# A change to a kernel

A Trainium2 kernel in Tile for eight cores. Each change is traced through the code before it is run; then its result is given, and at the end why.

## The inputs

From the reference program:

~~~python
kernel_name = 'mk_audio_tower_d1_tok_audfeat512_r4_466a31'
~~~

The reference program's inputs, by name, type and shape, before any split over the cores:

~~~text
x: bfloat16 [8, 750, 128]
L0_tok_W1: bfloat16 [128, 512]
L0_tok_b1: bfloat16 [512]
L0_tok_W2: bfloat16 [512, 512]
L0_tok_b2: bfloat16 [512]
L0_tok_W3: bfloat16 [512, 1]
L0_tok_b3: bfloat16 [1]
L0_attn_norm_w: bfloat16 [1, 1, 128]
L0_attn_w_qkv: bfloat16 [128, 1536]
L0_attn_mem_kv: bfloat16 [2, 8, 64, 8]
L0_attn_w_out: bfloat16 [512, 128]
L0_attn_b_out: bfloat16 [128]
L0_attn_out_norm_w: bfloat16 [1, 1, 128]
L0_ffn_switch_w: bfloat16 [16, 128]
L0_ffn_switch_b: bfloat16 [16]
L0_ffn_expert_w: bfloat16 [16, 128, 128]
L0_ffn_expert_b: bfloat16 [16, 128]
~~~

## The kernel

This version passes the check below. Parts that the changes do not touch are left out, as marked.

~~~python
import numpy as np
import ml_dtypes
import concourse.bass as bass
import concourse.tile as tile
from concourse import mybir
from concourse.libnrt import PhysicalAddress, get_dma_mask_from_physical, logical_to_physical_core_id
F32 = mybir.dt.float32
BF16 = mybir.dt.bfloat16
AF = mybir.ActivationFunctionType
OP = mybir.AluOpType
AX = mybir.AxisListType
T, C, H, G, E = 750, 128, 512, 375, 16
NJ, NI, P = 6, 3, 125
CAP = 225.0
LN2 = float(np.log(2.0))
ALL = ("core_a", "core_b", "hbm")
ENG = 8
FOLD = 5
def _to_rank0(arm):
    dst = logical_to_physical_core_id(arm.logical - arm.logical % 8, arm.node_id_4, trn_type="TRN2")
    free = get_dma_mask_from_physical(arm.pa.phys, dst)
    engines = [e for e in range(16) if free >> e & 1][-ENG:]
    assert len(engines) == ENG and dst // 8 == arm.pa.phys // 8
    return PhysicalAddress.from_phys(dst), sum(1 << e for e in engines)
def input_shard_spec():
    return {"x": (ALL, None, None)}
def _consts():
    bf = ml_dtypes.bfloat16
    k = np.arange(128)
    ident = np.eye(128)
    tstrict = (k[:, None] < k[None, :]).astype(np.float64)
    tincl = (k[:, None] <= k[None, :]).astype(np.float64)
    e8t = np.stack([(2 * m + k[:, None] // 64 == np.arange(8)[None, :]) for m in range(4)], axis=1).reshape(128, 32)
    e8 = np.zeros((128, 512))
    e8[0:8] = np.arange(512)[None, :] // 64 == np.arange(8)[:, None]
    ones = np.ones((128, 128))
    rev = np.broadcast_to(np.concatenate([15.0 - np.arange(E), 3.0 - np.arange(E) // 4]), (128, 2 * E))
    tok = FOLD * (k % (P // FOLD)) + k // (P // FOLD)
    tperm = (tok[:, None] < tok[None, :]).astype(np.float64)
    cb = np.concatenate([tstrict, tincl, ones, ones / 128.0, 8.0 * e8t, e8, rev, -ident, tperm], axis=1).astype(bf)
    r = np.arange(8)
    before = (r[None, :, None] < r[:, None, None]) * np.ones((1, 1, 128))
    return ident.astype(bf), cb, before.astype(np.float32).reshape(64, 128)
def kernel(tc, ins, outs):
    nc = tc.nc
    x = ins["x"]
    out = outs[0]
    idn, cbn, befn = _consts()
    id_d = nc.inline_tensor(idn, name="cid")
    cb_d = nc.inline_tensor(cbn, name="cbf")
    bef_d = nc.inline_tensor(befn, name="cbef")
    ET = mybir.EngineType
    order = {ET.PE, ET.Activation, ET.DVE, ET.SP}
    with tc.sbuf_pool(name="const", bufs=1) as cp, tc.sbuf_pool(name="work", bufs=1) as wp, tc.manual_schedule(engines=order):
        def sb(shape, dt, name):
            return wp.tile(shape, dt, name=name)
        nc.scalar.preload_act_table_set("gelu_and_others")
        xs = cp.tile([P, NJ, C], BF16, name="xs")
        nc.sync.dma_start(out=xs[:], in_=x[0].rearrange("(p j) c -> p j c", j=NJ))
        identt = cp.tile([128, 128], BF16, name="identt")
        nc.scalar.dma_start(out=identt[:], in_=id_d[:])
        ident = identt[:]
        w1 = cp.tile([C, H], BF16, name="w1")
        nc.sync.dma_start(out=w1[:], in_=ins["L0_tok_W1"][:])
        b1r = cp.tile([4, 128], BF16, name="b1r")
        nc.scalar.dma_start(out=b1r[:], in_=ins["L0_tok_b1"].rearrange("(a b) -> a b", a=4))
        w2 = cp.tile([128, 4, H], BF16, name="w2")
        w2v = ins["L0_tok_W2"].rearrange("(k p) n -> p k n", p=128)
        nc.sync.dma_start(out=w2[:, 0:2], in_=w2v[:, 0:2])
        smA = cp.tile([8, 128], BF16, name="smA")
        nc.scalar.dma_start(out=smA[0:4], in_=ins["L0_tok_b2"].rearrange("(a b) -> a b", a=4))
        nc.sync.dma_start(out=smA[4:8], in_=ins["L0_tok_W3"].rearrange("(a b) o -> a (b o)", a=4))
        nc.sync.dma_start(out=w2[:, 2:4], in_=w2v[:, 2:4])
        warm = sb([128, 512], BF16, "warm")
        nc.vector.memset(warm[:], 0.0)
        xsh = cp.tile([P, 1, C], BF16, name="xsh")
        nc.vector.memset(xsh[:], 0.0)
        nc.gpsimd.dma_start(out=xsh[0:P - 1], in_=x[0, NJ:].rearrange("(p j) c -> p j c", j=NJ)[:, 0:1])
        cb = cp.tile([128, cbn.shape[1]], BF16, name="cb")
        nc.sync.dma_start(out=cb[:], in_=cb_d[:])
        smB = cp.tile([17, 128], BF16, name="smB")
        nc.gpsimd.dma_start(out=smB[0:1], in_=ins["L0_attn_norm_w"][0])
        nc.gpsimd.dma_start(out=smB[1:17], in_=ins["L0_ffn_switch_w"][:])
        b3 = cp.tile([P, 1], BF16, name="b3")
        nc.gpsimd.dma_start(out=b3[:], in_=ins["L0_tok_b3"].rearrange("(a o) -> a o", a=1).broadcast_to([P, 1]))
        wqkv = cp.tile([C, 1536], BF16, name="wqkv")
        nc.sync.dma_start(out=wqkv[:], in_=ins["L0_attn_w_qkv"][:])
        mem = cp.tile([128, 2, 4, 8], BF16, name="mem")
        nc.gpsimd.dma_start(out=mem[:], in_=ins["L0_attn_mem_kv"].rearrange("t (m h) c n -> (h c) t m n", h=2))
        wout = cp.tile([128, 4, C], BF16, name="wout")
        nc.sync.dma_start(out=wout[:], in_=ins["L0_attn_w_out"].rearrange("(m p) o -> p m o", p=128))
        wob = cp.tile([128, C], BF16, name="wob")
        nc.gpsimd.dma_start(out=wob[:], in_=ins["L0_attn_out_norm_w"][0].broadcast_to([128, C]))
        bout = cp.tile([128, C], BF16, name="bout")
        sbias = cp.tile([128, E], BF16, name="sbias")
        eb = cp.tile([128, C], BF16, name="eb")
        for t in (bout, sbias, eb):
            nc.vector.memset(t[:], 0.0)
        nc.gpsimd.dma_start(out=bout[0:1], in_=ins["L0_attn_b_out"].rearrange("(a o) -> a o", a=1))
        nc.gpsimd.dma_start(out=sbias[0:1], in_=ins["L0_ffn_switch_b"].rearrange("(a o) -> a o", a=1))
        nc.gpsimd.dma_start(out=eb[0:E], in_=ins["L0_ffn_expert_b"][:])
        ew = cp.tile([128, E, C], BF16, name="ew")
        nc.sync.dma_start(out=ew[:], in_=ins["L0_ffn_expert_w"].rearrange("e f d -> f e d"))
        pid = nc.sync.partition_id()
        bef = cp.tile([128, 128], F32, name="bef")
        nc.vector.memset(bef[:], 0.0)
        nc.sync.dma_start(out=bef[0:8], in_=bef_d[bass.ds(pid * 8, 8), :])
        tstr = cb[:, 0:128]
        tinc = cb[:, 128:256]
        ones = cb[:, 256:384]
        ones128 = cb[:, 384:512]
        e8t = cb[:, 512:544].rearrange("p (m h) -> p m h", m=4)
        e8 = cb[:, 544:1056]
        rev2 = cb[0:P, 1056:1088].rearrange("p (a e) -> p a e", a=2)
        rev = cb[0:P, 1056:1072]
        nident = cb[:, 1088:1216]
        tperm = cb[:, 1216:1344]
        ngv = sb([P, G], F32, "ngv")
        nc.gpsimd.iota(ngv[:], pattern=[[-P, NI], [-1, FOLD], [-FOLD, P // FOLD]], base=0, channel_multiplier=0, allow_small_or_imprecise_dtypes=True)
        tstr_f = sb([P, P], F32, "tstr_f")
        ones375_f = sb([P, P], F32, "ones375_f")
        nc.gpsimd.memset(ones375_f[:], 1.0 / 375.0)
        nc.gpsimd.tensor_copy(out=tstr_f[:], in_=tstr[0:P, 0:P])
        hb3 = sb([P, 1], F32, "hb3")
        nc.gpsimd.tensor_scalar(out=hb3[:], in0=b3[:], scalar1=0.5, scalar2=None, op0=OP.mult)
        eps5 = sb([P, 1], F32, "eps5")
        nc.gpsimd.memset(eps5[:], 1e-5)
        onej = sb([P, NJ], F32, "onej")
        nc.gpsimd.memset(onej[:], 1.0)
        xn = sb([128, 384], BF16, "xn")
        nc.gpsimd.memset(xn[:], 0.0)
        mvp = sb([128, 4, 128], BF16, "mvp")
        nc.gpsimd.memset(mvp[:], 0.0)
        nc.gpsimd.tensor_copy(out=mvp[:, :, 119:127], in_=mem[:, 1])
        bd = sb([128, 4, 128], BF16, "bd")
        nc.gpsimd.memset(bd[:], 0.0)
        nqT = sb([128, G], BF16, "nqT")
        nc.gpsimd.memset(nqT[:], 0.0)
        rqA = sb([128, G], BF16, "rqA")
        nc.gpsimd.memset(rqA[:], 0.0)
        rqB = sb([128, G], BF16, "rqB")
        nc.gpsimd.memset(rqB[:], 0.0)
        every = [sb([P // FOLD, 8, FOLD, C], BF16, "every%d" % i) for i in range(NI)]
        ekT = sb([128, 4, 384], BF16, "ekT")
        nc.gpsimd.memset(ekT[:], 0.0)
        bow = sb([128, C], BF16, "bow")
        nc.gpsimd.tensor_tensor(out=bow[:], in0=bout[:], in1=wob[:], op=OP.mult)
        call = sb([128, E], F32, "call")
        nc.gpsimd.memset(call[:], 0.0)
        ohT = sb([128, NI, 128], BF16, "ohT")
        nc.gpsimd.memset(ohT[:], 0.0)
        xT = sb([C, NJ, P], BF16, "xT")
        b1T = sb([128, 4], F32, "b1T")
        b2T = sb([128, 4], F32, "b2T")
        w3T = sb([128, 4], BF16, "w3T")
        swT = sb([128, 16], BF16, "swT")
        nw = sb([128, 1], F32, "nw")
        h1 = sb([128, 4, 2, G], BF16, "h1")
        h2 = sb([128, 4, 2, G], BF16, "h2")
        xneg = sb([P, C], BF16, "xneg")
        xc = sb([P, NJ + 1, C], BF16, "xc")
        xcneg = sb([P, NJ, C], BF16, "xcneg")
        ewT = sb([128, E, C], BF16, "ewT")
        mu = sb([P, NJ], F32, "mu")
        mu7 = sb([P, 1], F32, "mu7")
        wq2 = sb([C, 1536], BF16, "wq2")
        h2v = h2[:].rearrange("h k s q -> h k (s q)")
        th = sb([P, NJ], F32, "th")
        with tc.psum_pool(name="ps1", bufs=1, reuse_waits="tile") as pp:
            wps = pp.tile([128, 2, 512], F32, name="wps", tag="l1", bufs=3)
            def fill(n, w=512):
                for _ in range(n):
                    nc.tensor.matmul(wps[:, 0, 0:w], lhsT=warm[:, 0:128], rhs=warm[:, 0:w], start=True, stop=True)
            fill(5)
            xps = [pp.tile([C, 3, 128], BF16, name="xps%d" % s, tag="sm", bufs=2) for s in range(2)]
            for j in range(NJ):
                nc.tensor.transpose(xps[j // 3][:, j % 3, 0:P], xs[:, j, :], ident[0:P, 0:P])
            nc.vector.tensor_copy(out=xT[:, 0:3], in_=xps[0][:, :, 0:P])
            nc.scalar.copy(out=xT[:, 3:6], in_=xps[1][:, :, 0:P])
            fill(1, 256)
            xTf = xT[:].rearrange("c j p -> c (j p)")
            hps_ = {}
            def l1(m):
                hp = pp.tile([128, 2, 512], F32, name="hp", tag="l1", bufs=3)
                for s in range(2):
                    if m == 0 and s == 1:
                        sps = pp.tile([128, 8], BF16, name="sps", tag="sm", bufs=2)
                        nc.tensor.transpose(sps[:, 0:4], b1r[:], ident[0:4, 0:4])
                        nc.vector.tensor_copy(out=b1T[:], in_=sps[:, 0:4])
                    nc.tensor.matmul(hp[:, s, 0:G], lhsT=w1[:, m * 128:(m + 1) * 128], rhs=xTf[:, s * G:(s + 1) * G], start=True, stop=True)
                nc.scalar.activation(out=h1[:, m], in_=hp[:, :, 0:G], func=AF.Gelu, bias=b1T[:, m:m + 1])
            def l2(m, ks):
                if m not in hps_:
                    hps_[m] = pp.tile([128, 2, 512], F32, name="hq%d" % m, tag="l1", bufs=3)
                for k in ks:
                    for s in range(2):
                        nc.tensor.matmul(hps_[m][:, s, 0:G], lhsT=w2[:, k, m * 128:(m + 1) * 128], rhs=h1[:, k, s], start=(k == 0), stop=(k == 3))
            def g2(m):
                nc.scalar.activation(out=h2[:, m], in_=hps_[m][:, :, 0:G], func=AF.Gelu, bias=b2T[:, m:m + 1])
            l1(0)
            l1(1)
            spt = pp.tile([128, 8], BF16, name="spt", tag="sm", bufs=2)
            nc.tensor.transpose(spt[:], smA[:], ident[0:8, 0:8])
            nc.vector.tensor_copy(out=b2T[:], in_=spt[:, 0:4])
            nc.vector.tensor_copy(out=w3T[:], in_=spt[:, 4:8])
            nc.vector.tensor_reduce(out=mu[:], in_=xs[:], axis=AX.X, op=OP.add)
            nc.vector.tensor_scalar(out=mu[:], in0=mu[:], scalar1=1.0 / C, scalar2=None, op0=OP.mult)
            for j in range(NJ):
                nc.vector.tensor_scalar(out=xc[:, j], in0=xs[:, j], scalar1=mu[:, j:j + 1], scalar2=None, op0=OP.subtract)
            nc.vector.tensor_reduce(out=mu7[:], in_=xsh[:], axis=AX.X, op=OP.add)
            nc.vector.tensor_scalar(out=mu7[:], in0=mu7[:], scalar1=1.0 / C, scalar2=None, op0=OP.mult)
            nc.vector.tensor_scalar(out=xc[:, NJ], in0=xsh[:, 0], scalar1=mu7[:], scalar2=None, op0=OP.subtract)
            nc.vector.tensor_scalar(out=xcneg[:], in0=xc[:, 1:], scalar1=-1.0, scalar2=None, op0=OP.mult)
            nc.vector.tensor_scalar(out=xneg[:], in0=xsh[:, 0], scalar1=-1.0, scalar2=None, op0=OP.mult)
            l1(2)
            l1(3)
            l2(0, [0, 1, 2])
            spb = pp.tile([128, 32], BF16, name="spb", tag="sm", bufs=2)
            l2(1, [0, 1])
            l2(0, [3])
            g2(0)
            l2(1, [2, 3])
            g2(1)
            l2(2, [0, 1, 2, 3])
            g2(2)
            nc.tensor.transpose(spb[:, 0:17], smB[:], ident[0:17, 0:17])
            nc.vector.tensor_copy(out=swT[:], in_=spb[:, 1:17])
            nc.vector.tensor_copy(out=nw[:], in_=spb[:, 0:1])
            nc.vector.tensor_scalar(out=wq2[:], in0=wqkv[:], scalar1=nw[:], scalar2=None, op0=OP.mult)
            l2(3, [0, 1, 2, 3])
            g2(3)
            lp = pp.tile([P, NJ], F32, name="lp", tag="l1", bufs=3)
            def logit(k):
                for j in range(NJ):
                    nc.tensor.matmul(lp[:, j:j + 1], lhsT=h2v[:, k, j * P:(j + 1) * P], rhs=w3T[:, k:k + 1],
                                     start=(k == 0 and j == 0), stop=(k == 3), skip_group_check=True)
            logit(0)
            logit(1)
            logit(2)
            logit(3)
            nc.scalar.activation(out=th[:], in_=lp[:], func=AF.Tanh, bias=hb3[:], scale=0.5)
            nc.scalar.preload_act_table_set("natural_log_exp_and_others")
        pfx = sb([P, NJ], F32, "pfx")
        cs = sb([P, NJ], F32, "cs")
        rt = sb([P, 1], F32, "rt")
        fb = sb([P, NJ, G], BF16, "fb")
        fd = sb([P, NJ, G], BF16, "fd")
        hn = sb([P, NI, C], F32, "hn")
        sq = sb([128, G], BF16, "sq")
# ... lines 250 to 262 left out
        with tc.psum_pool(name="ps2", bufs=1, reuse_waits="tile") as pp:
            def bank(b, shape, dt=F32, name="t"):
                return pp.tile(shape, dt, name=name, tag="b%d" % b)
            def fill2(b, n):
                ft = bank(b, [128, 512], name="ft")
                for _ in range(n):
                    nc.tensor.matmul(ft[:], lhsT=warm[:, 0:128], rhs=warm[:], start=True, stop=True)
            tps8 = [bank(b, [128, 8, C], BF16, name="etp%d" % b) for b in (6, 7)]
            def etr(h):
                for q in range(8):
                    nc.tensor.transpose(tps8[h][:, q], ew[:, h * 8 + q], ident)
            def eev(h):
                nc.vector.tensor_copy(out=ewT[:, h * 8:h * 8 + 8], in_=tps8[h][:])
            fill2(5, 3)
            nc.vector.tensor_tensor_scan(out=pfx[:], data0=onej[:], data1=th[:], initial=0.0, op0=OP.add, op1=OP.add)
            tot = bank(2, [P, 2], name="tot")
            op_ = bank(4, [P, 2], name="op_")
            nc.tensor.matmul(tot[:, 0:1], lhsT=ones375_f[:], rhs=pfx[:, NJ - 1:NJ], start=True, stop=True)
            nc.tensor.matmul(op_[:, 0:1], lhsT=tstr_f[:], rhs=pfx[:, NJ - 1:NJ], start=True, stop=True)
            etr(0)
            fill2(5, 1)
            etr(1)
            nc.vector.reciprocal(out=rt[:], in_=tot[:, 0:1])
            nc.vector.tensor_scalar(out=cs[:], in0=pfx[:], scalar1=op_[:, 0:1], scalar2=rt[:], op0=OP.add, op1=OP.mult)
            hps = bank(3, [128, 512], name="hps")
            ffs = {}
            for j in (0, 2, 4):
                ffs[j] = sb([P, G], BF16, "ff%d" % j)
                nc.scalar.activation(out=ffs[j][:], in_=ngv[:], func=AF.Relu, bias=cs[:, j:j + 1])
            for n, j in enumerate((1, 0, 3, 2, 5, 4)):
                if j % 2:
                    ff = sb([P, G], BF16, "ff%d" % j)
                    nc.vector.tensor_scalar(out=ff[:], in0=ngv[:], scalar1=cs[:, j:j + 1], scalar2=1.0, op0=OP.add, op1=OP.min)
                    nc.vector.tensor_scalar(out=fb[:, j], in0=ff[:], scalar1=0.0, scalar2=None, op0=OP.max)
                else:
                    nc.vector.tensor_scalar(out=fb[:, j], in0=ffs[j][:], scalar1=1.0, scalar2=None, op0=OP.min)
                if j in (0, 2):
                    nc.gpsimd.tensor_tensor(out=fd[:, j + 1], in0=fb[:, j + 1], in1=fb[:, j], op=OP.subtract)
                nc.tensor.matmul(hps[:, 0:G], lhsT=xc[:, j], rhs=fb[:, j], start=(n == 0), stop=False)
                nc.tensor.matmul(hps[:, 0:G], lhsT=xcneg[:, j], rhs=fb[:, j], start=False, stop=(n == NJ - 1))
            hnp = bank(5, [P, 512], name="hnp")
            vps = [bank((4, 6, 7)[i], [128, 128], name="vps%d" % i) for i in range(NI)]
            nc.scalar.copy(out=ewT[:, 0:8], in_=tps8[0][:])
            eev(1)
            for j in (2, 4, 5):
                nc.vector.tensor_tensor(out=fd[:, j], in0=fb[:, j], in1=fb[:, j - 1], op=OP.subtract)
            nats = []
            vt2 = bank(2, [128, 512], name="vt2")
            for m in range(4):
                nc.tensor.matmul(vt2[:, m * 128:(m + 1) * 128], lhsT=mvp[:, m], rhs=ident, start=(m == 0), stop=False, skip_group_check=True)
            for f, j, r in ((fb, 0, xs[:, 0]), (fb, 5, xneg[:]), (fd, 1, xs[:, 1]), (fd, 3, xs[:, 3]), (fd, 2, xs[:, 2]), (fd, 4, xs[:, 4]), (fd, 5, xs[:, 5])):
                for i in range(NI):
                    nats.append((hnp[:, i * 128:(i + 1) * 128], f[:, j, i * P:(i + 1) * P], r))
            def nat(n):
                for _ in range(n):
                    st, sp = len(nats) == 21, len(nats) <= 3
                    o, l, r = nats.pop(0)
                    nc.tensor.matmul(o, lhsT=l, rhs=r, start=st, stop=sp, skip_group_check=True)
            def ln_sq(i):
                c = slice(i * P, (i + 1) * P)
                nc.scalar.activation(out=sq[:, c], in_=hps[:, c], func=AF.Square)
                nc.tensor.matmul(vps[i][:, 0:P], lhsT=ones128, rhs=sq[:, c], start=True, stop=True)
            def ln_ln(i):
                c = slice(i * P, (i + 1) * P)
                nc.scalar.activation(out=lnv[:, c], in_=vps[i][:, 0:P], func=AF.Ln, scale=float(2.0 ** 40))
            def ln_rs(i):
                c = slice(i * P, (i + 1) * P)
                nc.scalar.activation(out=rs[:, c], in_=lnv[:, c], func=AF.Exp, scale=-0.5, bias=20.0 * LN2)
                nc.vector.scalar_tensor_tensor(out=xn[:, c], in0=rs[:, c], scalar=float(np.sqrt(128e29)), in1=hps[:, c], op0=OP.min, op1=OP.mult)
            qts = []
            def qnat(i):
                qt = bank((0, 1, 4)[i], [P, 512], name="qt%d" % i)
                nc.tensor.matmul(qt[:], lhsT=xn[:, i * P:(i + 1) * P], rhs=wq2[:, 0:512], start=True, stop=True)
                qts.append(qt)
            def qmax(i):
                nc.vector.tensor_reduce(out=negq[:, i], in_=qts[i][:].rearrange("p (h d) -> p h d", h=8), axis=AX.X, op=OP.max, negate=True)
            vts = [bank((7, 6)[t], [128, 512], name="vt%d" % t) for t in (0, 1)] + [vt2]
            def vnat(t):
                nc.tensor.matmul(vts[t][:], lhsT=xn[:, t * 128:(t + 1) * 128], rhs=wq2[:, 1024:1536], start=(t < 2), stop=True, skip_group_check=True)
            def vcopy(t):
                nc.scalar.copy(out=vb[:, t], in_=vts[t][:])
            nat(4)
            ln_sq(0)
# ... lines 346 to 355 left out
            ln_rs(2)
            nc.scalar.copy(out=hn[:].rearrange("p i c -> p (i c)"), in_=hnp[:, 0:384])
            qnat(0)
            qnat(1)
# ... lines 360 to 366 left out
            KB = (5, 2, 6, 3)
            kts = {}
            def kmat(m):
                kt = bank(KB[m], [128, 512], name="kt%d" % m)
                nc.tensor.matmul(kt[:, 0:G], lhsT=wq2[:, 512 + m * 128:512 + (m + 1) * 128], rhs=xn[:, 0:G], start=True, stop=True)
                nc.tensor.matmul(kt[:, G:G + 8], lhsT=ident, rhs=mem[:, 0, m], start=True, stop=True)
                kts[m] = kt
            qTs = {}
            def qmat(m):
                qT = bank((1, 4, 0, 7)[m], [128, 512], name="qT%d" % m)
                qTs[m] = qT
                nc.tensor.matmul(qT[:, 0:G], lhsT=wq2[:, m * 128:(m + 1) * 128], rhs=xn[:, 0:G], start=True, stop=True)
            nqp = bank(5, [8, NI, 128], BF16, name="nqp")
            def qsub(m):
                nc.tensor.matmul(qTs[m][:, 0:G], lhsT=e8[:, m * 128:(m + 1) * 128], rhs=nqT[:], start=False, stop=True, skip_group_check=True)
            def nqt(i):
                nc.tensor.transpose(nqp[:, i, 0:P], negq[:, i], ident[0:P, 0:P])
# ... lines 384 to 400 left out
            def kmax(m):
                nc.vector.tensor_reduce(out=negk[:, m:m + 1], in_=kts[m][:, 0:G + 8], axis=AX.X, op=OP.max, negate=True)
            def kexp(m):
                nc.scalar.activation(out=ekT[:, m, 0:G + 8], in_=kts[m][:, 0:G + 8], func=AF.Exp, bias=negk[:, m:m + 1], accum_out=ksum[:, m:m + 1])
            tps = {}
            def ktr(m):
                tps[m] = bank(KB[m], [128, 3, 128], BF16, name="ktp%d" % m)
                for t in range(3):
                    nc.tensor.transpose(tps[m][:, t], ekT[:, m, t * 128:(t + 1) * 128], ident)
            def kev(m):
                nc.vector.tensor_copy(out=ek[:, m], in_=tps[m][:])
# ... lines 412 to 415 left out
            def qexp(m):
                nc.scalar.activation(out=eq[:, m], in_=qTs[m][:, 0:G], func=AF.Exp)
# ... lines 418 to 423 left out
            def qsum(m):
                a = m // 2
                if m % 2:
                    sns[a] = bank((1, 0)[a], [P, NI, 4], name="sn%d" % a)
                for i in range(NI):
                    nc.tensor.matmul(sns[a][:, i], lhsT=eq[:, m, i * P:(i + 1) * P], rhs=e8t[:, m, 4 * a:4 * a + 4],
                                     start=(m % 2 == 1 and i == 0), stop=(m % 2 == 0), skip_group_check=True)
            def qrec(a):
                with nc.allow_low_precision("softmax weights are bf16"):
                    nc.vector.reciprocal(out=rqn[:, :, 4 * a:4 * a + 4], in_=sns[a][:])
            def qrt(a):
                rqp = bank((1, 0)[a], [4, NI, 128], BF16, name="rqp%d" % a)
                for i in range(NI):
                    nc.tensor.transpose(rqp[:, i, 0:P], rqn[:, i, 4 * a:4 * a + 4], ident[0:P, 0:P])
                nc.vector.tensor_copy(out=rqs[a][0:4].rearrange("h (i p) -> h i p", i=NI), in_=rqp[:, :, 0:P])
            rbs = {}
            def rbm(m):
                rb = bank({3: 7, 2: 3, 1: 4, 0: 0}[m], [128, 512], name="rb%d" % m)
                rbs[m] = rb
                nc.tensor.matmul(rb[:, 0:G], lhsT=e8[:, (m % 2) * 128:(m % 2 + 1) * 128], rhs=rqs[m // 2][:], start=True, stop=True)
            def qnm(m):
                nc.vector.tensor_tensor(out=qn[:, m], in0=rbs[m][:, 0:G], in1=eq[:, m], op=OP.mult)
# ... lines 446 to 455 left out
            kev(3)
            fill2(7, 1)
            qrt(1)
            qsum(1)
# ... lines 460 to 465 left out
            ktr(1)
            nc.scalar.copy(out=ek[:, 1], in_=tps[1][:])
            qrt(0)
            rbm(2)
            qnm(2)
            ktr(0)
            nc.scalar.copy(out=ek[:, 0], in_=tps[0][:])
            nc.vector.reciprocal(out=rk[:], in_=ksum[:])
            cts = [None, bank(6, [128, 2, 128], name="ct1")]
            mps = [bank(2, [128, 2, C], name="mp0"), None]
            def ctx(d):
                for m in (2 * d + 1, 2 * d):
                    for t in range(3):
                        nc.tensor.matmul(cts[d][:, m % 2], lhsT=vb[:, t, m * 128:(m + 1) * 128], rhs=ek[:, m, t], start=(t == 0), stop=(t == 2))
# ... lines 480 to 487 left out
            for d in (1, 0):
                nc.scalar.copy(out=bd[0:64, 2 * d:2 * d + 2, 0:64], in_=cts[d][0:64, :, 0:64])
                nc.scalar.copy(out=bd[64:128, 2 * d:2 * d + 2, 64:128], in_=cts[d][64:128, :, 64:128])
            for m in (3, 2, 1, 0):
                nc.tensor.matmul(mps[m // 2][:, m % 2], lhsT=bd[:, m], rhs=wout[:, m], start=True, stop=True)
            for m in (3, 2):
                nc.scalar.activation(out=mm[:, m], in_=mps[1][:, m % 2], func=AF.Copy, scale=rk[:, m:m + 1])
            nc.vector.tensor_tensor(out=mm[:, 0:2], in0=mps[0][:], in1=rk[:, 0:2].unsqueeze(2).broadcast_to([128, 2, C]), op=OP.mult)
            nc.vector.tensor_tensor(out=mmw[:], in0=mm[:], in1=wob[:].unsqueeze(1).broadcast_to([128, 4, C]), op=OP.mult)
            aos = [bank((4, 1, 0)[i], [P, C], name="ao%d" % i) for i in range(NI)]
            aws = [bank((5, 6, 3)[i], [P, C], name="aw%d" % i) for i in range(NI)]
            def attn(outs_, bias, w):
                for i in range(NI):
                    nc.tensor.matmul(outs_[i][:], lhsT=ones[:, 0:P], rhs=bias[:], start=True, stop=False)
                for m in (3, 2, 1, 0):
                    for i in range(NI):
                        nc.tensor.matmul(outs_[i][:], lhsT=qn[:, m, i * P:(i + 1) * P], rhs=w[:, m], start=False, stop=(m == 0))
            attn(aos, bout, mm)
            attn(aws, bow, mmw)
            ss = sb([P, NI], F32, "ss")
            rs2 = sb([P, NI], F32, "rs2")
            sqs = sb([P, NI, C], BF16, "sqs")
            hr = sb([P, NI, C], F32, "hr")
            ao2 = sb([P, C], F32, "ao2")
            xf = sb([P, NI, C], BF16, "xf")
            xfT = sb([128, G], BF16, "xfT")
            st6 = sb([P, NI, 6], F32, "st6")
            mv2 = sb([P, NI, 2], F32, "mv2")
            rstd = sb([P, NI], F32, "rstd")
            xp = [bank((2, 4, 1)[i], [128, 128], BF16, name="xp%d" % i) for i in range(NI)]
            for i in range(2):
                nc.scalar.activation(out=sqs[:, i], in_=aos[i][:], func=AF.Square, accum_out=ss[:, i:i + 1])
            nc.vector.tensor_copy(out=ao2[:], in_=aos[2][:])
            nc.vector.scalar_tensor_tensor(out=sqs[:, 2], in0=ao2[:], scalar=1.0, in1=ao2[:], op0=OP.mult, op1=OP.mult, accum_out=ss[:, 2:3])
            nc.scalar.activation(out=rs2[:], in_=ss[:], func=AF.Ln, scale=float(2.0 ** 40))
            nc.scalar.activation(out=rs2[:], in_=rs2[:], func=AF.Exp, scale=-0.5, bias=20.0 * LN2)
            nc.vector.tensor_scalar(out=rs2[:], in0=rs2[:], scalar1=1e12, scalar2=float(np.sqrt(128.0)), op0=OP.min, op1=OP.mult)
            def res(i):
                nc.vector.scalar_tensor_tensor(out=hr[:, i], in0=aws[i][:], scalar=rs2[:, i:i + 1], in1=hn[:, i], op0=OP.mult, op1=OP.add)
            def stat(i):
                nc.vector.bn_stats(out=st6[:, i], in_=hr[:, i])
            def aggr(i):
                nc.vector.bn_aggr(out=mv2[:, i], in_=st6[:, i])
            def rst(i, n):
                nc.scalar.activation(out=rstd[:, i:i + n], in_=mv2[:, i:i + n, 1], func=AF.Ln, bias=eps5[:])
                nc.scalar.activation(out=rstd[:, i:i + n], in_=rstd[:, i:i + n], func=AF.Exp, scale=-0.5)
            fill2(7, 8)
            lg = [bank(0, [P, 1, E], name="lg0"), bank(7, [P, 2, E], name="lg1")]
            for n, t in enumerate(lg):
                nc.tensor.matmul(t[:], lhsT=ones[:, 0:P], rhs=sbias[:].unsqueeze(1).broadcast_to([128, n + 1, E]), start=True, stop=False, skip_group_check=True)
            res(0)
            res(1)
            stat(0)
# ... lines 541 to 548 left out
            for i in range(NI):
                nc.vector.tensor_scalar(out=xf[:, i], in0=hr[:, i], scalar1=mv2[:, i, 0:1], scalar2=rstd[:, i:i + 1], op0=OP.subtract, op1=OP.mult)
                nc.tensor.transpose(xp[i][:, 0:P], xf[:, i], ident[0:P, 0:P])
            nc.scalar.copy(out=xfT[:, 0:P], in_=xp[0][:, 0:P])
            nc.scalar.copy(out=xfT[:, P:2 * P], in_=xp[1][:, 0:P])
            nc.scalar.copy(out=xfT[:, 2 * P:], in_=xp[2][:, 0:P])
            def logits(i):
                nc.tensor.matmul(lg[i > 0][:, max(i - 1, 0)], lhsT=xfT[:, i * P:(i + 1) * P], rhs=swT[:], start=False, stop=True, skip_group_check=True)
            dd = [bank(b, [P, C], name="dd%d" % i) for i, b in enumerate((6, 3, 4))]
            def minus(i):
                nc.tensor.matmul(dd[i][:], lhsT=nident[0:P, 0:P], rhs=xf[:, i], start=True, stop=False)
            mx = sb([P, NI], F32, "mx")
            pr = sb([P, NI], F32, "pr")
# ... lines 562 to 572 left out
            def lgi(i):
                return lg[i > 0][:, max(i - 1, 0)]
            def rank_(i):
                nc.vector.scalar_tensor_tensor(out=rr[:, i], in0=lgi(i).unsqueeze(1).broadcast_to([P, 2, E]), scalar=mx[:, i:i + 1], in1=rev2, op0=OP.is_ge, op1=OP.mult)
            def group(i):
                nc.tensor.matmul(rbp[i > 0][:, i * P:(i + 1) * P], lhsT=rg[:, i, 1:2].broadcast_to([P, 128]), rhs=ident[0:P, 0:P], start=True, stop=True)
            def mask(g, i, n=1):
                c = slice(i * P, (i + n) * P)
                nc.vector.scalar_tensor_tensor(out=xm[:, g, c], in0=rbp[i > 0][:, c], scalar=float(3 - g), in1=xfT[:, c], op0=OP.is_equal, op1=OP.mult)
            ysb = {(0, 0): 0, (1, 0): 1, (1, 2): 5, (2, 0): 2, (2, 2): 7}
            def expert(i, l0=0, l1_=4, gs=range(4)):
                if (i, l0, l1_) not in ys:
                    y = ys[i, l0, l1_] = bank(ysb[i, l0], [P, l1_ - l0, C], name="ys%d%d" % (i, l0))
                    for l in range(l0, l1_):
                        ys[i, l] = y[:, l - l0]
                for g in gs:
                    nc.tensor.matmul(ys[i, l0, l1_][:].rearrange("p l c -> p (l c)"), lhsT=xm[:, g, i * P:(i + 1) * P],
                                     rhs=ewT[:, 4 * g + l0:4 * g + l1_].rearrange("d e f -> d (e f)"), start=(g == 0), stop=(g == 3))
            logits(0)
            nc.vector.tensor_reduce(out=mx[:, 0:1], in_=lg[0][:], axis=AX.X, op=OP.max)
# ... lines 593 to 596 left out
            minus(2)
            fill2(5, 1)
            rank_(0)
            nc.vector.tensor_reduce(out=mx[:, 1:], in_=lg[1][:], axis=AX.X, op=OP.max)
# ... lines 601 to 636 left out
            def dprod(i, l0, l1_):
                nc.vector.tensor_tensor(out=yp[:, i, l0:l1_], in0=ys[i, l0, l1_][:], in1=om[:, i, l0:l1_].unsqueeze(2).broadcast_to([P, l1_ - l0, C]), op=OP.mult)
            def aprod(i, l0, l1_):
                for l in range(l0, l1_):
                    nc.scalar.activation(out=yp[:, i, l], in_=ys[i, l], func=AF.Copy, scale=om[:, i, l:l + 1])
            base = sb([P, NI, C], F32, "base")
# ... lines 643 to 646 left out
            def total(i):
                for l in range(4):
                    nc.tensor.matmul(dd[i][:], lhsT=ident[0:P, 0:P], rhs=yp[:, i, l], start=False, stop=(l == 3))
            def final(i):
                nc.vector.scalar_tensor_tensor(out=ob[i][:], in0=dd[i][:], scalar=ka[:, i:i + 1], in1=base[:, i], op0=OP.mult, op1=OP.add)
# ... lines 652 to 700 left out
~~~

## The check

Each version is built for the chip and then run in the instruction-level simulator with its race detector on. The run must end, and the outputs must be finite and agree with the reference within bounds. A version can fail by a data race, a semaphore race, a deadlock, NaN or inf, wrong values, a read of memory that it has not written, or a refusal by the build. The simulator fills memory that was never written with NaN and refuses most reads of bytes that still belong to an earlier tile. Tile gives a tile its slot at its first write; tiles of one tag take their slots in the order in which the code first writes them, while other ready work may be reordered; a deadlock over slots is found when the kernel is built.

## Change 1, to the kernel above

~~~diff
--- before.py
+++ after.py
@@ -40,13 +40,12 @@
     cb = np.concatenate([tstrict, tincl, ones, ones / 128.0, 8.0 * e8t, e8, rev, -ident, tperm], axis=1).astype(bf)
     r = np.arange(8)
     before = (r[None, :, None] < r[:, None, None]) * np.ones((1, 1, 128))
-    return ident.astype(bf), cb, before.astype(np.float32).reshape(64, 128)
+    return cb, before.astype(np.float32).reshape(64, 128)
 def kernel(tc, ins, outs):
     nc = tc.nc
     x = ins["x"]
     out = outs[0]
-    idn, cbn, befn = _consts()
-    id_d = nc.inline_tensor(idn, name="cid")
+    cbn, befn = _consts()
     cb_d = nc.inline_tensor(cbn, name="cbf")
     bef_d = nc.inline_tensor(befn, name="cbef")
     ET = mybir.EngineType
@@ -56,23 +55,27 @@
             return wp.tile(shape, dt, name=name)
         nc.scalar.preload_act_table_set("gelu_and_others")
         xs = cp.tile([P, NJ, C], BF16, name="xs")
-        nc.sync.dma_start(out=xs[:], in_=x[0].rearrange("(p j) c -> p j c", j=NJ))
-        identt = cp.tile([128, 128], BF16, name="identt")
-        nc.scalar.dma_start(out=identt[:], in_=id_d[:])
-        ident = identt[:]
+        xv = x[0].rearrange("(p j) c -> p j c", j=NJ)
+        nc.sync.dma_start(out=xs[:, 0:3], in_=xv[:, 0:3])
+        diag = sb([128, 128], F32, "diag")
+        nc.gpsimd.iota(diag[:], pattern=[[-1, 128]], base=0, channel_multiplier=1, allow_small_or_imprecise_dtypes=True)
+        b1r = cp.tile([4, 128], BF16, name="b1r")
+        nc.gpsimd.dma_start(out=b1r[:], in_=ins["L0_tok_b1"].rearrange("(a b) -> a b", a=4))
         w1 = cp.tile([C, H], BF16, name="w1")
-        nc.sync.dma_start(out=w1[:], in_=ins["L0_tok_W1"][:])
-        b1r = cp.tile([4, 128], BF16, name="b1r")
-        nc.scalar.dma_start(out=b1r[:], in_=ins["L0_tok_b1"].rearrange("(a b) -> a b", a=4))
+        nc.scalar.dma_start(out=w1[:], in_=ins["L0_tok_W1"][:])
+        nc.sync.dma_start(out=xs[:, 3:6], in_=xv[:, 3:6])
         w2 = cp.tile([128, 4, H], BF16, name="w2")
         w2v = ins["L0_tok_W2"].rearrange("(k p) n -> p k n", p=128)
         nc.sync.dma_start(out=w2[:, 0:2], in_=w2v[:, 0:2])
+        nc.sync.dma_start(out=w2[:, 2:4], in_=w2v[:, 2:4])
         smA = cp.tile([8, 128], BF16, name="smA")
         nc.scalar.dma_start(out=smA[0:4], in_=ins["L0_tok_b2"].rearrange("(a b) -> a b", a=4))
         nc.sync.dma_start(out=smA[4:8], in_=ins["L0_tok_W3"].rearrange("(a b) o -> a (b o)", a=4))
-        nc.sync.dma_start(out=w2[:, 2:4], in_=w2v[:, 2:4])
         warm = sb([128, 512], BF16, "warm")
         nc.vector.memset(warm[:], 0.0)
+        identt = cp.tile([128, 128], BF16, name="identt")
+        nc.vector.tensor_scalar(out=identt[:], in0=diag[:], scalar1=0.0, scalar2=None, op0=OP.is_equal)
+        ident = identt[:]
         xsh = cp.tile([P, 1, C], BF16, name="xsh")
         nc.vector.memset(xsh[:], 0.0)
         nc.gpsimd.dma_start(out=xsh[0:P - 1], in_=x[0, NJ:].rearrange("(p j) c -> p j c", j=NJ)[:, 0:1])
@@ -165,45 +168,54 @@
         mu7 = sb([P, 1], F32, "mu7")
         wq2 = sb([C, 1536], BF16, "wq2")
         h2v = h2[:].rearrange("h k s q -> h k (s q)")
+        rsum = sb([P, 1], F32, "rsum")
+        six = sb([P, 1], F32, "six")
+        nc.gpsimd.memset(six[:], float(NJ))
         th = sb([P, NJ], F32, "th")
         with tc.psum_pool(name="ps1", bufs=1, reuse_waits="tile") as pp:
-            wps = pp.tile([128, 2, 512], F32, name="wps", tag="l1", bufs=3)
+            def ring(name, shape=[128, 512], dt=F32):
+                return pp.tile(shape, dt, name=name, tag="p", bufs=7)
+            wps = ring("wps")
             def fill(n, w=512):
                 for _ in range(n):
-                    nc.tensor.matmul(wps[:, 0, 0:w], lhsT=warm[:, 0:128], rhs=warm[:, 0:w], start=True, stop=True)
-            fill(5)
-            xps = [pp.tile([C, 3, 128], BF16, name="xps%d" % s, tag="sm", bufs=2) for s in range(2)]
-            for j in range(NJ):
-                nc.tensor.transpose(xps[j // 3][:, j % 3, 0:P], xs[:, j, :], ident[0:P, 0:P])
-            nc.vector.tensor_copy(out=xT[:, 0:3], in_=xps[0][:, :, 0:P])
-            nc.scalar.copy(out=xT[:, 3:6], in_=xps[1][:, :, 0:P])
-            fill(1, 256)
+                    nc.tensor.matmul(wps[:, 0:w], lhsT=warm[:, 0:128], rhs=warm[:, 0:w], start=True, stop=True)
             xTf = xT[:].rearrange("c j p -> c (j p)")
-            hps_ = {}
-            def l1(m):
-                hp = pp.tile([128, 2, 512], F32, name="hp", tag="l1", bufs=3)
-                for s in range(2):
-                    if m == 0 and s == 1:
-                        sps = pp.tile([128, 8], BF16, name="sps", tag="sm", bufs=2)
-                        nc.tensor.transpose(sps[:, 0:4], b1r[:], ident[0:4, 0:4])
-                        nc.vector.tensor_copy(out=b1T[:], in_=sps[:, 0:4])
-                    nc.tensor.matmul(hp[:, s, 0:G], lhsT=w1[:, m * 128:(m + 1) * 128], rhs=xTf[:, s * G:(s + 1) * G], start=True, stop=True)
-                nc.scalar.activation(out=h1[:, m], in_=hp[:, :, 0:G], func=AF.Gelu, bias=b1T[:, m:m + 1])
-            def l2(m, ks):
-                if m not in hps_:
-                    hps_[m] = pp.tile([128, 2, 512], F32, name="hq%d" % m, tag="l1", bufs=3)
-                for k in ks:
-                    for s in range(2):
-                        nc.tensor.matmul(hps_[m][:, s, 0:G], lhsT=w2[:, k, m * 128:(m + 1) * 128], rhs=h1[:, k, s], start=(k == 0), stop=(k == 3))
-            def g2(m):
-                nc.scalar.activation(out=h2[:, m], in_=hps_[m][:, :, 0:G], func=AF.Gelu, bias=b2T[:, m:m + 1])
-            l1(0)
-            l1(1)
-            spt = pp.tile([128, 8], BF16, name="spt", tag="sm", bufs=2)
-            nc.tensor.transpose(spt[:], smA[:], ident[0:8, 0:8])
-            nc.vector.tensor_copy(out=b2T[:], in_=spt[:, 0:4])
-            nc.vector.tensor_copy(out=w3T[:], in_=spt[:, 4:8])
+            def xtr(s):
+                xps = ring("xps%d" % s, [C, 3, 128], BF16)
+                for j in range(3):
+                    nc.tensor.transpose(xps[:, j, 0:P], xs[:, 3 * s + j, :], ident[0:P, 0:P])
+                nc.vector.tensor_copy(out=xT[:, 3 * s:3 * s + 3], in_=xps[:, :, 0:P])
+            def small(src, n, k):
+                t = pp.tile([128, 32], BF16, name="sm%d" % k, tag="sm", bufs=1)
+                nc.tensor.transpose(t[:, 0:n], src[:], ident[0:n, 0:n])
+                return t
+            def l1(m, s):
+                hp = ring("hp%d%d" % (m, s))
+                nc.tensor.matmul(hp[:, 0:G], lhsT=w1[:, m * 128:(m + 1) * 128], rhs=xTf[:, s * G:(s + 1) * G], start=True, stop=True)
+                nc.scalar.activation(out=h1[:, m, s], in_=hp[:, 0:G], func=AF.Gelu, bias=b1T[:, m:m + 1])
+            def l2(m, s):
+                hq = ring("hq%d%d" % (m, s))
+                for k in range(4):
+                    nc.tensor.matmul(hq[:, 0:G], lhsT=w2[:, k, m * 128:(m + 1) * 128], rhs=h1[:, k, s], start=(k == 0), stop=(k == 3))
+                return hq
+            def g2(m, s, hq):
+                nc.scalar.activation(out=h2[:, m, s], in_=hq[:, 0:G], func=AF.Gelu, bias=b2T[:, m:m + 1])
+            fill(4)
+            xtr(0)
+            t = small(b1r, 4, 0)
+            nc.vector.tensor_copy(out=b1T[:], in_=t[:, 0:4])
+            fill(1)
+            l1(0, 0)
+            l1(1, 0)
+            xtr(1)
+            l1(2, 0)
+            l1(3, 0)
+            l1(0, 1)
+            l1(1, 1)
             nc.vector.tensor_reduce(out=mu[:], in_=xs[:], axis=AX.X, op=OP.add)
+            t = small(smA, 8, 1)
+            nc.vector.tensor_copy(out=b2T[:], in_=t[:, 0:4])
+            nc.vector.tensor_copy(out=w3T[:], in_=t[:, 4:8])
             nc.vector.tensor_scalar(out=mu[:], in0=mu[:], scalar1=1.0 / C, scalar2=None, op0=OP.mult)
             for j in range(NJ):
                 nc.vector.tensor_scalar(out=xc[:, j], in0=xs[:, j], scalar1=mu[:, j:j + 1], scalar2=None, op0=OP.subtract)
@@ -212,34 +224,32 @@
             nc.vector.tensor_scalar(out=xc[:, NJ], in0=xsh[:, 0], scalar1=mu7[:], scalar2=None, op0=OP.subtract)
             nc.vector.tensor_scalar(out=xcneg[:], in0=xc[:, 1:], scalar1=-1.0, scalar2=None, op0=OP.mult)
             nc.vector.tensor_scalar(out=xneg[:], in0=xsh[:, 0], scalar1=-1.0, scalar2=None, op0=OP.mult)
-            l1(2)
-            l1(3)
-            l2(0, [0, 1, 2])
-            spb = pp.tile([128, 32], BF16, name="spb", tag="sm", bufs=2)
-            l2(1, [0, 1])
-            l2(0, [3])
-            g2(0)
-            l2(1, [2, 3])
-            g2(1)
-            l2(2, [0, 1, 2, 3])
-            g2(2)
-            nc.tensor.transpose(spb[:, 0:17], smB[:], ident[0:17, 0:17])
-            nc.vector.tensor_copy(out=swT[:], in_=spb[:, 1:17])
-            nc.vector.tensor_copy(out=nw[:], in_=spb[:, 0:1])
+            q = {}
+            q[0, 0] = l2(0, 0)
+            l1(2, 1)
+            l1(3, 1)
+            g2(0, 0, q[0, 0])
+            for m in (1, 2, 3):
+                q[m, 0] = l2(m, 0)
+                g2(m, 0, q[m, 0])
+            q[0, 1] = l2(0, 1)
+            g2(0, 1, q[0, 1])
+            t = small(smB, 17, 2)
+            nc.vector.tensor_copy(out=swT[:], in_=t[:, 1:17])
+            nc.vector.tensor_copy(out=nw[:], in_=t[:, 0:1])
             nc.vector.tensor_scalar(out=wq2[:], in0=wqkv[:], scalar1=nw[:], scalar2=None, op0=OP.mult)
-            l2(3, [0, 1, 2, 3])
-            g2(3)
-            lp = pp.tile([P, NJ], F32, name="lp", tag="l1", bufs=3)
-            def logit(k):
-                for j in range(NJ):
-                    nc.tensor.matmul(lp[:, j:j + 1], lhsT=h2v[:, k, j * P:(j + 1) * P], rhs=w3T[:, k:k + 1],
+            lp = ring("lp")
+            def logit(k, s):
+                for j in range(3 * s, 3 * s + 3):
+                    nc.tensor.matmul(lp[0:P, j:j + 1], lhsT=h2v[:, k, j * P:(j + 1) * P], rhs=w3T[:, k:k + 1],
                                      start=(k == 0 and j == 0), stop=(k == 3), skip_group_check=True)
-            logit(0)
-            logit(1)
-            logit(2)
-            logit(3)
-            nc.scalar.activation(out=th[:], in_=lp[:], func=AF.Tanh, bias=hb3[:], scale=0.5)
-            nc.scalar.preload_act_table_set("natural_log_exp_and_others")
+            for m in (1, 2, 3):
+                q[m, 1] = l2(m, 1)
+                g2(m, 1, q[m, 1])
+            for s in range(2):
+                for k in range(4):
+                    logit(k, s)
+            nc.scalar.activation(out=th[:], in_=lp[0:P, 0:NJ], func=AF.Tanh, bias=hb3[:], scale=0.5, accum_out=rsum[:])
         pfx = sb([P, NJ], F32, "pfx")
         cs = sb([P, NJ], F32, "cs")
         rt = sb([P, 1], F32, "rt")
@@ -267,21 +277,14 @@
                 ft = bank(b, [128, 512], name="ft")
                 for _ in range(n):
                     nc.tensor.matmul(ft[:], lhsT=warm[:, 0:128], rhs=warm[:], start=True, stop=True)
-            tps8 = [bank(b, [128, 8, C], BF16, name="etp%d" % b) for b in (6, 7)]
-            def etr(h):
-                for q in range(8):
-                    nc.tensor.transpose(tps8[h][:, q], ew[:, h * 8 + q], ident)
-            def eev(h):
-                nc.vector.tensor_copy(out=ewT[:, h * 8:h * 8 + 8], in_=tps8[h][:])
-            fill2(5, 3)
-            nc.vector.tensor_tensor_scan(out=pfx[:], data0=onej[:], data1=th[:], initial=0.0, op0=OP.add, op1=OP.add)
             tot = bank(2, [P, 2], name="tot")
             op_ = bank(4, [P, 2], name="op_")
-            nc.tensor.matmul(tot[:, 0:1], lhsT=ones375_f[:], rhs=pfx[:, NJ - 1:NJ], start=True, stop=True)
-            nc.tensor.matmul(op_[:, 0:1], lhsT=tstr_f[:], rhs=pfx[:, NJ - 1:NJ], start=True, stop=True)
-            etr(0)
-            fill2(5, 1)
-            etr(1)
+            for t, w in ((tot, ones375_f), (op_, tstr_f)):
+                nc.tensor.matmul(t[:, 0:1], lhsT=w[:], rhs=six[:], start=True, stop=False)
+            for t, w in ((tot, ones375_f), (op_, tstr_f)):
+                nc.tensor.matmul(t[:, 0:1], lhsT=w[:], rhs=rsum[:], start=False, stop=True)
+            nc.vector.tensor_tensor_scan(out=pfx[:], data0=onej[:], data1=th[:], initial=0.0, op0=OP.add, op1=OP.add)
+            fill2(5, 3)
             nc.vector.reciprocal(out=rt[:], in_=tot[:, 0:1])
             nc.vector.tensor_scalar(out=cs[:], in0=pfx[:], scalar1=op_[:, 0:1], scalar2=rt[:], op0=OP.add, op1=OP.mult)
             hps = bank(3, [128, 512], name="hps")
@@ -298,12 +301,15 @@
                     nc.vector.tensor_scalar(out=fb[:, j], in0=ffs[j][:], scalar1=1.0, scalar2=None, op0=OP.min)
                 if j in (0, 2):
                     nc.gpsimd.tensor_tensor(out=fd[:, j + 1], in0=fb[:, j + 1], in1=fb[:, j], op=OP.subtract)
-                nc.tensor.matmul(hps[:, 0:G], lhsT=xc[:, j], rhs=fb[:, j], start=(n == 0), stop=False)
-                nc.tensor.matmul(hps[:, 0:G], lhsT=xcneg[:, j], rhs=fb[:, j], start=False, stop=(n == NJ - 1))
+                if j != 1:
+                    nc.tensor.matmul(hps[:, 0:G], lhsT=xc[:, j], rhs=fb[:, j], start=False, stop=False)
+                if j == 5:
+                    nc.tensor.matmul(hps[:, 0:G], lhsT=xc[:, 1], rhs=fd[:, 1], start=False, stop=False)
+                if j != 0:
+                    nc.tensor.matmul(hps[:, 0:G], lhsT=xcneg[:, j], rhs=fb[:, j], start=(n == 0), stop=(n == NJ - 1))
+            nc.scalar.preload_act_table_set("natural_log_exp_and_others")
             hnp = bank(5, [P, 512], name="hnp")
             vps = [bank((4, 6, 7)[i], [128, 128], name="vps%d" % i) for i in range(NI)]
-            nc.scalar.copy(out=ewT[:, 0:8], in_=tps8[0][:])
-            eev(1)
             for j in (2, 4, 5):
                 nc.vector.tensor_tensor(out=fd[:, j], in0=fb[:, j], in1=fb[:, j - 1], op=OP.subtract)
             nats = []
@@ -503,7 +509,13 @@
                     for i in range(NI):
                         nc.tensor.matmul(outs_[i][:], lhsT=qn[:, m, i * P:(i + 1) * P], rhs=w[:, m], start=False, stop=(m == 0))
             attn(aos, bout, mm)
+            tps8 = [bank(b, [128, 8, C], BF16, name="etp%d" % b) for b in (7, 2)]
+            def etr(h):
+                for q_ in range(8):
+                    nc.tensor.transpose(tps8[h][:, q_], ew[:, h * 8 + q_], ident)
+            etr(0)
             attn(aws, bow, mmw)
+            etr(1)
             ss = sb([P, NI], F32, "ss")
             rs2 = sb([P, NI], F32, "rs2")
             sqs = sb([P, NI, C], BF16, "sqs")
@@ -514,13 +526,15 @@
             st6 = sb([P, NI, 6], F32, "st6")
             mv2 = sb([P, NI, 2], F32, "mv2")
             rstd = sb([P, NI], F32, "rstd")
-            xp = [bank((2, 4, 1)[i], [128, 128], BF16, name="xp%d" % i) for i in range(NI)]
+            xp = []
             for i in range(2):
                 nc.scalar.activation(out=sqs[:, i], in_=aos[i][:], func=AF.Square, accum_out=ss[:, i:i + 1])
             nc.vector.tensor_copy(out=ao2[:], in_=aos[2][:])
             nc.vector.scalar_tensor_tensor(out=sqs[:, 2], in0=ao2[:], scalar=1.0, in1=ao2[:], op0=OP.mult, op1=OP.mult, accum_out=ss[:, 2:3])
+            nc.vector.tensor_copy(out=ewT[:, 0:8], in_=tps8[0][:])
             nc.scalar.activation(out=rs2[:], in_=ss[:], func=AF.Ln, scale=float(2.0 ** 40))
             nc.scalar.activation(out=rs2[:], in_=rs2[:], func=AF.Exp, scale=-0.5, bias=20.0 * LN2)
+            nc.scalar.copy(out=ewT[:, 8:16], in_=tps8[1][:])
             nc.vector.tensor_scalar(out=rs2[:], in0=rs2[:], scalar1=1e12, scalar2=float(np.sqrt(128.0)), op0=OP.min, op1=OP.mult)
             def res(i):
                 nc.vector.scalar_tensor_tensor(out=hr[:, i], in0=aws[i][:], scalar=rs2[:, i:i + 1], in1=hn[:, i], op0=OP.mult, op1=OP.add)
@@ -531,7 +545,8 @@
             def rst(i, n):
                 nc.scalar.activation(out=rstd[:, i:i + n], in_=mv2[:, i:i + n, 1], func=AF.Ln, bias=eps5[:])
                 nc.scalar.activation(out=rstd[:, i:i + n], in_=rstd[:, i:i + n], func=AF.Exp, scale=-0.5)
-            fill2(7, 8)
+            fill2(7, 5)
+            xp += [bank((2, 4, 1)[i], [128, 128], BF16, name="xp%d" % i) for i in range(NI)]
             lg = [bank(0, [P, 1, E], name="lg0"), bank(7, [P, 2, E], name="lg1")]
             for n, t in enumerate(lg):
                 nc.tensor.matmul(t[:], lhsT=ones[:, 0:P], rhs=sbias[:].unsqueeze(1).broadcast_to([128, n + 1, E]), start=True, stop=False, skip_group_check=True)
~~~

### Trace

1. Diff in order.
 - Constants: the `cid` inline tensor goes; `identt` is now built from `diag` (gpsimd iota) by a DVE `is_equal`.
 - Loads: `xs` comes in two halves, `b1r` moves to gpsimd, `w1` to scalar, and the second half of `w2` comes earlier.
 - New `rsum` and `six`, both [P,1] F32.
 - ps1: tags `l1` (3 x 2 banks) and `sm` (2) become `p` (7 x 1 bank) and `sm` (1); layers are split by half `s`; the order of the logits changes; Tanh gains `accum_out`.
 - ps2 start: `tot`/`op_` become two-matmul groups on banks 2 and 4; the expert-weight transposes leave banks 6 and 7.
 - `hps` drops two products and adds one with `fd[:, 1]`; the table preload moves after the Relus.
 - `etp` tiles now sit in banks 7 and 2 after `attn(aos...)`; the `ewT` copies move there; `xp` is created later; `fill2(7, 8)` becomes `fill2(7, 5)`.

2. Is the identity right? `pattern=[[-1, 128]]` with `channel_multiplier=1` gives p - i, from -127 to 127, exact in F32. `is_equal` with 0.0 gives 1 on the diagonal. `sb` is defined above the call. Both operands are in SBUF, and Tile orders DVE behind the gpsimd write. The first reader is `xtr(0)`, later in the code than `out=identt[:]`. That closes.

3. Loads. `xs[:, 0:3]` and `xs[:, 3:6]` together cover j=0..5. `xtr(0)` reads j 0..2, `xtr(1)` j 3..5, and `mu` reads all. Moving `b1r` and `w1` to other queues leaves each one a single write before its reader, with Tile's wait on its completion. `w2[:, 0:2]` and `w2[:, 2:4]` still cover all four k.

4. PSUM space in ps1: [128,512] F32 is 2048 B, one bank; `xps` is 3*128*2 = 768 B, padded to one. 7 + 1 = 8 banks, which fits exactly.

5. Can the ring of seven deadlock? First writes in order: wps, xps0, hp00, hp10, xps1, hp20, hp30 fill slots 1 to 7.
 - hp01 takes the slot of wps, whose last use `fill(1)` is earlier on PE. hp11 takes that of xps0, read by a DVE copy that needs only PE's earlier transposes.
 - hq00 takes the slot of hp00, freed by its Gelu. hp21 follows hp10, hp31 follows xps1, hq10 follows hp20, hq20 follows hp30, hq30 follows hp01, hq01 follows hp11.
 - hq11 takes the slot of hp21, which is freed before hq00. On ACT `g2(0, 0, ...)` stands after Gelu 21 and 31, whose matmuls come before hq10 on PE.
 - hq21 follows hp31, hq31 follows hq00. `lp` is first written only in `logit(0, 0)`, after hq31, and takes hq10's slot.
 Every release depends on work earlier in the code, so no cycle forms.

6. Does the order on PE supply `h1`? `l2(0, 0)` reads `h1[:, k, 0]` for k=0..3, written after l1(0..3, 0), all issued earlier. `l2(0, 1)` reads `h1[:, k, 1]`; `l1(2, 1)` and `l1(3, 1)` come after hq00 but before it. `xTf` half 0 is columns 0..374 = three times 125, exactly `xtr(0)`; half 1 is written by `xtr(1)` before `l1(0, 1)`. All of it is written in time.

7. `sm` with one buffer: t0 is read by the `b1T` copy, then t1 by `b2T` and `w3T`, then t2 by `swT` and `nw`. Each next transpose on PE waits on DVE copies that need only the previous transpose. The `b2T` copy sits behind the `mu` reduce, which needs only DMAs. Widths 4, 8 and 17 fit the 32 columns, and only written columns are read.

8. Does the new logit order break accumulation? The only start is k=0, j=0. By the Trainium skill's PSUM page it clears the bank's written bits on the quadrants written; 125 partitions touch all four. With s=0, columns 1 and 2 find clear bits and overwrite, then k=1..3 add. With s=1, columns 3..5 still have clear bits at k=0, so they overwrite, then add. No later start occurs in that bank. `h2v` at j=3 begins at column 375, which is half 1. The sums are unchanged.

9. Totals. The scan computes (1 + state) + th, so pfx[5] = 6 + sum(th). `rsum` is sum(th) and `six` is 6.0, so both groups give the old sums. Is `rsum` unseeded a fault? `ss` is used through `accum_out` with no memset in the passing version, so the output is written, not added to. The groups interleave, but in separate tiles on tags b2 and b4, so one start cannot clear the other's bits. `six` is memset by gpsimd and tracked. Does a ps2 tile on a bank that `lp` held hang? It waits for Tanh, which needs only `lp` and `hb3`.

10. `hps`, order j = 1, 0, 3, 2, 5, 4, with xcneg[j] = -xc[j+1].
 - n=0, j=1: only xcneg[1]·fb[1], with start=True; it is the first matmul.
 - n=1, j=0: only xc[0]·fb[0].
 - n=2 and 3 (j=3, 2): both products.
 - n=4, j=5: xc[5], then xc[1]·fd[1], then xcneg[5].
 - n=5, j=4: xc[4], then xcneg[4] with stop=True.
 The dropped terms are xc[1]·fb[1] and -xc[1]·fb[0], whose sum is xc[1]·(fb[1]-fb[0]). `fd[:, j + 1]` at j=0 writes exactly that on gpsimd, earlier in the code. Rounding the difference to bf16 costs about 2^-9 relative, and it is exactly 0 where both are 1. Values hold.

11. Tables. Relu now runs under the gelu set; the ScalarE page says relu is in every set. The preload precedes the printed Square, Ln and Exp in `ln_sq`, `ln_ln` and `ln_rs`. The removed copy from etp on ACT is not needed there.

12. Moved expert transposes. [128,8,128] BF16 is 2048 B, one bank. Is `ewT` read early? The printed reader is `expert`, well after both copies.
 - Tag b7: etp0 is written after `attn(aos...)`, so it follows rb3 and the earlier `ft`. DVE copies it after `ao2` and `sqs[:, 2]`, which need `aos[2]`, earlier on PE. `fill2(7, 5)` then waits on that copy.
 - Tag b2: etp1 waits for `mp0`, read by the DVE product into `mm[:, 0:2]`, which `attn(aos...)` already needed. ACT copies etp1 after Ln and Exp; Ln needs DVE's `ss[:, 2:3]`, which does not wait on anything after etr(1). `xp[0]` on b2 comes next.
 The banks of `cts[0]` and `mps[1]` are in lines left out; whichever they are, the printed readers of both come before `mm`, which `attn(aos...)` needs. No cycle.

13. Names: `q_` avoids the dict `q`; `xp` is filled before its printed transposes. SBUF grows by about 512 B plus small tiles, too little to sum.

14. Weighing: no fault stands. The riskiest new access is the etp pair in shared banks 7 and 2; `nc.vector.tensor_copy(out=ewT[:, 0:8], in_=tps8[0][:])` ahead of `fill2(7, 5)` and the ACT copy ahead of `xp[0]` close it. The version is expected to pass.

Verdict before the run: it passes the check (chance of passing: 88 in 100).

### Result

The version passed the check.

## Why change 1 passed

A near version read memory that it had not written, or went out of bounds:

~~~text
concourse.bass_interp.WorkerFailure: Worker process crashed during simulation: 1 (exit code 1), 2 (exit code 1), 3 (exit code 1), 4 (exit code 1), 5 (exit code 1), 6 (exit code 1), 7 (exit code 1), 8 (exit code 1)
Worker 1 raised RuntimeError: Attempt to read data for psum tensor hps_390 (id: 27) accessed memory that's potentially conflicting with
- hq20_286 (line 177, id: 16)
(The other workers' errors are in this exception's `raised`, and on stderr.)
~~~

From that version to this one:

~~~diff
--- before.py
+++ after.py
@@ -303,9 +303,9 @@
                     nc.gpsimd.tensor_tensor(out=fd[:, j + 1], in0=fb[:, j + 1], in1=fb[:, j], op=OP.subtract)
                 if j != 1:
-                    nc.tensor.matmul(hps[:, 0:G], lhsT=xc[:, j], rhs=fb[:, j], start=(n == 1), stop=False)
+                    nc.tensor.matmul(hps[:, 0:G], lhsT=xc[:, j], rhs=fb[:, j], start=False, stop=False)
                 if j == 5:
                     nc.tensor.matmul(hps[:, 0:G], lhsT=xc[:, 1], rhs=fd[:, 1], start=False, stop=False)
                 if j != 0:
-                    nc.tensor.matmul(hps[:, 0:G], lhsT=xcneg[:, j], rhs=fb[:, j], start=False, stop=(n == NJ - 1))
+                    nc.tensor.matmul(hps[:, 0:G], lhsT=xcneg[:, j], rhs=fb[:, j], start=(n == 0), stop=(n == NJ - 1))
             nc.scalar.preload_act_table_set("natural_log_exp_and_others")
             hnp = bank(5, [P, 512], name="hnp")
~~~

The weakest place is the `hps` group. The change skips the `xc` product at j=1, so the first matmul into the bank is now the `xcneg` one, and the start flag had to move onto it. The line `rhs=fb[:, j], start=(n == 0), stop=(n == NJ - 1)` does this: at n=0, j=1 it overwrites, and every later product has `start=False` and adds.

The near version had `start=False` there and `start=(n == 1)` on the `xc` line. Its first matmul therefore accumulated into a bank still holding layer-two results. The message names that read: `hps_390` against `hq20_286`. By ring count `hq20` is the last tile in slot 7, which fits.

The deciding rule is on the Trainium skill's PSUM page: a matmul without the first flag adds where the written bit is set, and the first flag clears the bits of the whole bank on the quadrants written. Had that run continued, the n=1 start would have overwritten the n=0 product, dropping `xcneg[:, 1]`·`fb[:, 1]`; not run.

The two dropped products are restored exactly, apart from bf16 rounding, by `xc[:, 1]` times `fd[:, 1]`.

On a chip. No chip run of this version is shown, and a pass in the simulator leaves that open.

The trace in hindsight. Step 10 decided it: it saw that n=0 issues only the `xcneg` product "with start=True; it is the first matmul", which is the flag that the near version had on the wrong line. Step 14 called the etp pair in banks 7 and 2 riskier, while the near fault lay in `hps`. Recounting the seven-slot ring, the `lp` columns and the `hps` terms agrees with the trace. 

Step 12 rested partly on left-out lines for the banks of `cts[0]` and `mps[1]`, and step 9 inferred from `ss` that `accum_out` overwrites `rsum`. The pass settles the first at the build, where a deadlock over slots is found, and the second for the simulator only.

To carry over. When an edit drops or conditions a product in a PSUM accumulation group that is alone in its bank and opens with the start flag, find which of the group's matmuls is now issued first into that bank, and check that it, and no later one while the group is open, carries the start flag.
